# A change to a kernel

A Trainium2 kernel in Tile for eight cores. Each change is traced through the code before it is run; then its result is given, and at the end why.

## The inputs

From the reference program:

~~~python
kernel_name = 'mk_xattn_seq_d2_seqx_r4_47969e'
~~~

The reference program's inputs, by name, type and shape, before any split over the cores:

~~~text
x: bfloat16 [8, 256, 320]
ctx_768: bfloat16 [8, 77, 192]
L0_xattn_Wq: bfloat16 [320, 320]
L0_xattn_Wk: bfloat16 [192, 320]
L0_xattn_Wv: bfloat16 [192, 320]
L0_xattn_Wq_ca: bfloat16 [4, 320]
L0_xattn_Wk_ca: bfloat16 [192, 320]
L0_xattn_Wv_ca: bfloat16 [192, 320]
L0_xattn_Wout: bfloat16 [320, 320]
L0_xattn_b_out: bfloat16 [320]
L1_xattn_Wq: bfloat16 [320, 320]
L1_xattn_Wk: bfloat16 [192, 320]
L1_xattn_Wv: bfloat16 [192, 320]
L1_xattn_Wo: bfloat16 [320, 320]
L1_xattn_bo: bfloat16 [320]
~~~

## The kernel

This version passes the check below. Parts that the changes do not touch are left out, as marked.

~~~python
import math
import ml_dtypes
import numpy as np
from concourse import masks, mybir
from concourse.engine_type import EngineType
from concourse.libnrt import PhysicalAddress, get_dma_mask_from_physical, logical_to_physical_core_id
BF = mybir.dt.bfloat16
F32 = mybir.dt.float32
U32 = mybir.dt.uint32
AF = mybir.ActivationFunctionType
OP = mybir.AluOpType
AX = mybir.AxisListType
N0, N1, N2 = 10, 2, 2
# ... lines 14 to 16 left out
C_M8, C_SEL, C_MROW, C_S4, C_RS, C_W = 0, 24, 29, 30, 34, 290
def _consts():
    c = np.zeros((128, C_W), np.float32)
    p = np.arange(128)
    for k in range(3):
        for h in range(8):
            c[:, C_M8 + 8 * k + h] = ((128 * k + p) // 40 == h) & (128 * k + p < 320)
    for r in range(5):
        c[:, C_SEL + r] = p % 32 == r
    c[:, C_MROW] = p % 32 == 8
    for g in range(4):
        c[32 * g + 4, C_S4 + g] = 1.0
    for j in range(2):
        for g in range(4):
            for t in range(4):
                c[73 + t, C_RS + 128 * j + 32 * g + 4 * j + t] = 1.0
    idx = np.linspace(0, 191, 256).astype(np.int64)
    e = np.zeros((128, 2, 256), np.float32)
    for q in range(256):
        e[idx[q] % 128, idx[q] // 128, q] = 1.0
    return c.astype(ml_dtypes.bfloat16), e.astype(ml_dtypes.bfloat16)
def kernel(tc, ins, outs):
    nc = tc.nc
    out = outs[0]
    PE, ACT, DVE, POOL, SP = nc.tensor, nc.scalar, nc.vector, nc.gpsimd, nc.sync
    cnp, enp = _consts()
    cdram = nc.inline_tensor(cnp, name="kconst")
    edram = nc.inline_tensor(enp, name="kexpand")
    R40 = 1.0 / math.sqrt(40.0)
    with tc.sbuf_pool(name="sb", bufs=1) as sb, \
            tc.psum_pool(name="pM", bufs=5) as pM, \
            tc.psum_pool(name="pA", bufs=2) as pA, \
            tc.psum_pool(name="pT", bufs=1) as pT:
        def S(shape, name, dt=BF):
            return sb.tile(shape, dt, name=name)
        def tM(name, shape):
            return pM.tile(shape, F32, name=name, tag="M")
        def tA(name, shape):
            return pA.tile(shape, F32, name=name, tag="A")
        def tT(name, shape):
            return pT.tile(shape, BF, name=name, tag="T")
        xq = S([128, 2, 384], "xq")
        ctxn = S([77, 192], "ctxn")
        cst = S([128, C_W], "cst")
        idt = S([128, 128], "idt")
        ex = S([128, 2, 256], "ex")
        wqca = S([4, 384], "wqca")
        wq, wout = S([128, 3, 384], "wq"), S([128, 3, 384], "wout")
        wq1, wo1 = S([128, 3, 320], "wq1"), S([128, 3, 320], "wo1")
        wk, wv = S([96, 2, 320], "wk"), S([96, 2, 320], "wv")
        wk1, wv1 = S([96, 2, 320], "wk1"), S([96, 2, 320], "wv1")
        wkca, wvca = S([96, 2, 384], "wkca"), S([96, 2, 384], "wvca")
        w2 = S([33, 384], "w2")
        bo33 = S([33, 320], "bo33")
        warm = S([128, 256], "warm")
        DVE.memset(warm[:], 0.0)
        DVE.memset(xq[:, :, 320:384], 0.0)
        masks.make_identity(nc, idt[:])
        SP.dma_start(out=xq[:, :, 0:320], in_=ins["x"][0].rearrange("(t p) d -> p t d", p=128))
        ACT.dma_start(out=cst[:], in_=cdram[:, :])
        ACT.dma_start(out=ctxn[:], in_=ins["ctx_768"][0])
        SP.dma_start(out=wqca[:, 0:320], in_=ins["L0_xattn_Wq_ca"][:, :])
        ACT.preload_act_table_set("exp_and_others")
        def ld320(eng, t, name):
            eng.dma_start(out=t[:, 0:2, 0:320], in_=ins[name][0:256, :].rearrange("(c p) d -> p c d", p=128))
            eng.dma_start(out=t[0:64, 2, 0:320], in_=ins[name][256:320, :])
        def ld192(eng, t, name):
            eng.dma_start(out=t[:, :, 0:320], in_=ins[name].rearrange("(c p) d -> p c d", p=96))
        ld320(SP, wq, "L0_xattn_Wq")
        ld192(SP, wk, "L0_xattn_Wk")
        ld192(SP, wkca, "L0_xattn_Wk_ca")
        ld192(SP, wv, "L0_xattn_Wv")
        ld320(SP, wout, "L0_xattn_Wout")
        ld192(SP, wvca, "L0_xattn_Wv_ca")
        SP.dma_start(out=w2[32:33, 0:320], in_=ins["L0_xattn_b_out"][:].unsqueeze(0))
        SP.dma_start(out=ex[:], in_=edram[:, :, :])
        ld192(SP, wk1, "L1_xattn_Wk")
        ld320(SP, wq1, "L1_xattn_Wq")
        ld192(SP, wv1, "L1_xattn_Wv")
        ld320(SP, wo1, "L1_xattn_Wo")
        SP.dma_start(out=bo33[32:33, :], in_=ins["L1_xattn_bo"][:].unsqueeze(0))
# ... lines 98 to 122 stand in the diff
        m1pad = S([128, 2, 128], "m1pad")
# ... lines 124 to 303 stand in the diff
            DVE.tensor_tensor(out=tm[:], in0=po[:, :, 0:32], in1=rz[:].unsqueeze(2).to_broadcast([n, 8, 32]), op=OP.mult)
            s2 = S([n, 32], f"s2{s}", F32)
            DVE.tensor_reduce(out=s2[:], in_=tm[:].rearrange("p h j -> p j h"), axis=AX.X, op=OP.add)
            m2 = S([n, 8], f"m2{s}", F32)
# ... lines 308 to 461 stand in the diff
                for arm in tc.SwitchCoreId([EngineType.Pool], n=128):
                    r = arm.logical % 8
                    base = arm.logical - r
                    if r == 0:
                        tot = 0
                        for s in range(1, 8):
                            src = logical_to_physical_core_id(base + s, arm.node_id_4)
                            tot += bin(get_dma_mask_from_physical(src, int(arm))).count("1")
                        if t == 0:
                            cc.wait_entry_barrier(synchronizes=[])
                        cc.wait_inc(recv, tot, acquire=[every[:, t]])
                    else:
                        dst_ = logical_to_physical_core_id(base, arm.node_id_4)
                        pa = PhysicalAddress.from_phys(dst_, node_id=arm.node_id_4)
                        cc.remote_dma(every[:, t, r - 1, :], fin[:, t, :], remote_sem=recv, pid=pa.pnc, routing_id=arm.pa.rid,
                                      dma_engine_mask=get_dma_mask_from_physical(int(arm), dst_))
        for t in range(2):
            SP.dma_start(out=od[t, :, 0, :], in_=fin[:, t, :])
            SP.dma_start(out=od[t, :, 1:8, :], in_=every[:, t])
~~~

## The check

Each version is built for the chip and then run in the instruction-level simulator with its race detector on. The run must end, and the outputs must be finite and agree with the reference within bounds. A version can fail by a data race, a semaphore race, a deadlock, NaN or inf, wrong values, a read of memory that it has not written, or a refusal by the build. The simulator fills memory that was never written with NaN and refuses most reads of bytes that still belong to an earlier tile. Tile gives a tile its slot at its first write; tiles of one tag take their slots in the order in which the code first writes them, while other ready work may be reordered; a deadlock over slots is found when the kernel is built. The race detector takes semaphore waits and drains, with what follows from them, as order. Queue order serves between TensorE's matmuls and transposes, except in the row-tile case below; on another engine it does not order a compute instruction's write after an earlier compute instruction's read, whatever the distance. It also counts as data races, when nothing orders them, two engines on one PSUM bank and 32-partition quadrant, reads included; two matmuls from different row tiles of one tiling mode into one bank and quadrant; and two Pool instructions in which different Q7 cores both read or both write the same 16 partitions, the cores being counted from each operand's start partition. A wait on an engine's compute instruction covers its earlier compute instructions. Most reads of SBUF or PSUM bytes last written under another tensor's name are refused, padding included.

## Change 1, to the kernel above

~~~diff
--- before.py
+++ after.py
@@ -98,25 +98,13 @@
         def zero(eng, ap):
             eng.memset(ap.bitcast(U32), 0)
         wqcablk = S([128, 3, 128], "wqcablk")
-        zero(DVE, wqcablk[:])
-        DVE.memset(wqca[:, 320:384], 0.0)
         mpad = S([128, 3, 128], "mpad")
-        zero(DVE, mpad[:])
         wqp = S([128, 3, 8, 64], "wqp")
-        zero(POOL, wq[64:128, 2, :])
-        zero(POOL, wq[:, :, 320:384])
-        zero(DVE, wqp[:])
         wkp = S([96, 2, 8, 64], "wkp")
-        zero(DVE, wkp[:])
-        POOL.memset(wkca[:, :, 320:384], 0.0)
         m0pad = S([128, 2, 128], "m0pad")
-        zero(POOL, m0pad[:])
         v0x = S([73, 8, 41], "v0x")
-        POOL.memset(v0x[:], 1.0)
         g2blk = S([128, 3, 8, 32], "g2blk")
-        zero(POOL, g2blk[:])
         xg = S([128, 2, 8, 33], "xg")
-        POOL.memset(xg[:, :, :, 32:33], 1.0)
         wk1p = S([96, 2, 20, 32], "wk1p")
         wq1p = S([128, 3, 20, 32], "wq1p")
         v1x = S([77, 20, 17], "v1x")
@@ -124,180 +112,193 @@
         hsn = S([128, 2, 384], "hsn")
         on = S([128, 2, 384], "on")
         p2t = S([33, 256], "p2t")
+        k1m = S([128, 4, 77], "k1m")
+        every = S([128, 2, 7, 320], "every")
         xt = S([128, 3, 256], "xt")
         u = S([128, 256], "u")
         ca1a = S([128, 2, 192], "ca1a")
         ctxt = S([96, 2, 77], "ctxt")
         wqt = S([128, 3, 320], "wqt")
-        pw = tM("pwarm", [128, 256])
+        g2s = S([128, 3, 32], "g2s")
+        k0p = S([128, 4, 73], "k0p")
+        k1p = S([128, 5, 77], "k1p")
+        q0t = S([128, 2, 4, 128], "q0t")
+        ca2A, ca2B = S([128, 2, 128], "ca2A"), S([128, 2, 64], "ca2B")
+        ecA, ecB = S([128, 4, 2, 2, 128], "ecA"), S([128, 4, 2, 2, 64], "ecB")
+        mt0, mt1 = S([128, 2, 128], "mt0"), S([128, 2, 128], "mt1")
+        e0 = S([73, 2, 2, 4, 128], "e0")
+        hst = S([128, 3, 2, 128], "hst")
+        x1t = S([128, 3, 2, 128], "x1t")
+        q1t = S([128, 2, 5, 128], "q1t")
+        e1 = S([77, 2, 4, 5, 128], "e1")
+        ot = S([128, 3, 2, 128], "ot")
+        fin = S([128, 2, 320], "fin")
+        T = {}
+        zero(DVE, wqcablk[:])
+        DVE.memset(wqca[:, 320:384], 0.0)
+        zero(DVE, mpad[:])
+        zero(DVE, wqp[:])
+        zero(DVE, wkp[:])
+        zero(POOL, wq[64:128, 2, :])
+        zero(POOL, wq[:, :, 320:384])
+        POOL.memset(wkca[:, :, 320:384], 0.0)
+        zero(POOL, g2blk[:])
+        zero(POOL, m0pad[:])
+        POOL.memset(v0x[:], 1.0)
+        POOL.memset(xg[:, :, :, 32:33], 1.0)
         def busy(n, src):
             for _ in range(n):
                 PE.matmul(pw[:], lhsT=src, rhs=warm[:], start=True, stop=True)
-        with tc.manual_schedule(engines={EngineType.PE}):
-            busy(N0, warm[:, 0:128])
-            pt = tT("ptx", [128, 2, 3, 128])
-            for t in range(2):
-                for c in range(3):
-                    PE.transpose(pt[:, t, c, :], xq[:, t, 128 * c:128 * c + 128], idt[:])
-            for t in range(2):
-                DVE.tensor_copy(out=xt[:, :, 128 * t:128 * t + 128], in_=pt[:, t])
-            pwc = tA("pwqca", [128, 3, 4])
-            for c in range(3):
-                PE.matmul(pwc[:, c, :], lhsT=wqca[:, 128 * c:128 * c + 128], rhs=idt[0:4, 0:4], start=True, stop=True)
-            pr = tA("pca", [128, 2, 192])
-            for j in range(2):
-                PE.matmul(pr[:, j, :], lhsT=cst[0:77, C_RS + 128 * j:C_RS + 128 * j + 128], rhs=ctxn[:], start=True, stop=True)
-            ACT.copy(out=ca1a[:], in_=pr[:])
+        def U_blk():
             for c in range(3):
                 DVE.tensor_tensor(
                     out=wqcablk[:, c, :].rearrange("p (g w) -> p g w", g=4)[:, :, 0:8].rearrange("p g (j t) -> p g j t", j=2),
-                    in0=pwc[:, c, :].unsqueeze(1).unsqueeze(1).to_broadcast([128, 4, 2, 4]),
+                    in0=T["pwc"][:, c, :].unsqueeze(1).unsqueeze(1).to_broadcast([128, 4, 2, 4]),
                     in1=cst[:, C_M8 + 8 * c:C_M8 + 8 * c + 8].rearrange("p (g j) -> p g j", j=2).unsqueeze(3).to_broadcast([128, 4, 2, 4]),
                     op=OP.mult)
-            busy(N1, xq[:, 0, 0:128])
-            pu = tA("pu", [128, 256])
-            for c in range(3):
-                PE.matmul(pu[:], lhsT=wqcablk[:, c, :], rhs=xt[:, c, :], start=c == 0, stop=c == 2)
-            DVE.tensor_scalar(out=u[:], in0=pu[:], scalar1=R40, scalar2=cst[:, C_MROW:C_MROW + 1], op0=OP.mult, op1=OP.add)
-            pc = tA("pctx", [96, 2, 77])
-            for k in range(2):
-                PE.matmul(pc[:, k, :], lhsT=ctxn[:, 96 * k:96 * k + 96], rhs=idt[0:77, 0:77], start=True, stop=True)
-            ACT.copy(out=wqp[:, :, :, 0:40], in_=wq[:, :, 0:320].rearrange("p c (h d) -> p c h d", h=8))
-            ACT.copy(out=ctxt[:], in_=pc[:])
-            busy(N2, xq[:, 0, 0:128])
-            ptw = tT("ptw", [128, 3, 320])
-            for co in range(3):
-                for ci in range(3):
-                    n = 128 if ci < 2 else 64
-                    PE.transpose(ptw[:, co, 128 * ci:128 * ci + n], wq[0:n, ci, 128 * co:128 * co + 128], idt[0:n, 0:n])
-            ACT.copy(out=wqt[:], in_=ptw[:])
-        tl = [tM("pc1", [128, 2, 256]) for _ in range(4)]
-        for j in range(2):
-            for g in range(4):
-                PE.matmul(tl[g][:, j, :], lhsT=ca1a[32 * g:32 * g + 32, j, 0:128], rhs=u[32 * g:32 * g + 32, :],
-                          start=True, stop=True, tile_position=(32 * g, 0))
-        for g in range(4):
-            DVE.tensor_reduce(out=mpad[:, 0:2, 32 * g + 8], in_=tl[g][:], axis=AX.X, op=OP.max, negate=True)
-        tl = [tM("pc1b", [128, 256]) for _ in range(4)]
-        for j in range(2):
-            for g in range(4):
-                PE.matmul(tl[g][64 * j:64 * j + 64, :], lhsT=ca1a[32 * g:32 * g + 32, j, 128:192], rhs=u[32 * g:32 * g + 32, :],
+        def ptw(co):
+            if co == 0:
+                T["ptw"] = tT("ptw", [128, 3, 320])
+            for ci in range(3):
+                n = 128 if ci < 2 else 64
+                PE.transpose(T["ptw"][:, co, 128 * ci:128 * ci + n], wq[0:n, ci, 128 * co:128 * co + 128], idt[0:n, 0:n])
+        def pc1():
+            T["pc1"] = [tM("pc1", [128, 2, 256]) for _ in range(4)]
+            for j in range(2):
+                for g in range(4):
+                    PE.matmul(T["pc1"][g][:, j, :], lhsT=ca1a[32 * g:32 * g + 32, j, 0:128], rhs=u[32 * g:32 * g + 32, :],
+                              start=True, stop=True, tile_position=(32 * g, 0))
+        def redA(g):
+            DVE.tensor_reduce(out=mpad[:, 0:2, 32 * g + 8], in_=T["pc1"][g][:], axis=AX.X, op=OP.max, negate=True)
+        def pc1b(g):
+            T["pc1b", g] = tM("pc1b", [128, 256])
+            for j in range(2):
+                PE.matmul(T["pc1b", g][64 * j:64 * j + 64, :], lhsT=ca1a[32 * g:32 * g + 32, j, 128:192], rhs=u[32 * g:32 * g + 32, :],
                           start=True, stop=True, tile_position=(32 * g, 64 * j))
-        for g in range(4):
-            DVE.tensor_reduce(out=mpad[:, 2, 32 * g + 8:32 * g + 9], in_=tl[g][:], axis=AX.X, op=OP.max, negate=True)
-        POOL.tensor_copy(out=wkp[:, :, :, 0:40], in_=wk[:].rearrange("p c (h d) -> p c h d", h=8))
-        def headmask(name, w):
-            pk = tA("p" + name, [128, 3, 4])
+        def redB(g):
+            DVE.tensor_reduce(out=mpad[:, 2, 32 * g + 8:32 * g + 9], in_=T["pc1b", g][:], axis=AX.X, op=OP.max, negate=True)
+        def pca2(s):
+            n, c0 = (128, 0) if s == 0 else (64, 128)
+            pr2 = T["pca2", s] = tA("pca2", [128, 2, n])
+            for j in range(2):
+                PE.matmul(pr2[:, j, :], lhsT=cst[0:77, C_RS + 128 * j:C_RS + 128 * j + 128], rhs=ctxn[:, c0:c0 + n], start=j == 0, stop=False)
+            for j in range(2):
+                PE.matmul(pr2[:, j, :], lhsT=mpad[:, j if s == 0 else 2, :],
+                          rhs=idt[:] if s == 0 else idt[:, 64 * j:64 * j + 64], start=False, stop=j == 1)
+        def pc2(s, gs):
+            n, ca = (128, ca2A) if s == 0 else (64, ca2B)
+            for g in gs:
+                T["pc2", s, g] = tM("pc2", [128, 2, 2 * n])
+            for kt in range(2):
+                for g in gs:
+                    PE.matmul(T["pc2", s, g][:, kt, :], lhsT=u[32 * g:32 * g + 32, 128 * kt:128 * kt + 128],
+                              rhs=ca[32 * g:32 * g + 32, :, :], start=True, stop=True, tile_position=(32 * g, 0))
+        def exp2(s, g):
+            ec = ecA if s == 0 else ecB
+            ACT.activation(out=ec[:, g].rearrange("p k j c -> p k (j c)"), in_=T["pc2", s, g][:], func=AF.Exp)
+        def head4(name, w):
+            pk = T[name] = tA("p" + name, [128, 3, 4])
             for c in range(3):
                 for k in range(2):
                     PE.matmul(pk[:, c, :], lhsT=w[:, k, 128 * c:128 * c + 128], rhs=ctxt[:, k, 73:77], start=k == 0, stop=k == 1)
+        def headblk(name):
             o = S([128, 3, 32], name)
             sk = S([128, 3, 4], "s" + name)
-            ACT.copy(out=sk[:], in_=pk[:])
+            ACT.copy(out=sk[:], in_=T[name][:])
             POOL.tensor_tensor(
                 out=o[:].rearrange("p c (h t) -> p c h t", h=8),
                 in0=sk[:].unsqueeze(2).to_broadcast([128, 3, 8, 4]),
                 in1=cst[:, C_M8:C_M8 + 24].rearrange("p (c h) -> p c h", h=8).unsqueeze(3).to_broadcast([128, 3, 8, 4]),
                 op=OP.mult)
             return o
-        q0t = S([128, 2, 4, 128], "q0t")
-        def q0(t):
-            pq = tA("pq0", [128, 4, 128])
+        def pk0():
+            T["pk0"] = tA("pk0", [128, 4, 73])
             for c in range(4):
+                for k in range(2):
+                    PE.matmul(T["pk0"][:, c, :], lhsT=wkp[:, k, 2 * c:2 * c + 2, :], rhs=ctxt[:, k, 0:73], start=k == 0, stop=k == 1)
+        def pq0(t, cs):
+            if cs[0] == 0:
+                T["pq0", t] = tA("pq0", [128, 4, 128])
+            for c in cs:
                 for k in range(3):
-                    PE.matmul(pq[:, c, :], lhsT=wqp[:, k, 2 * c:2 * c + 2, :], rhs=xt[:, k, 128 * t:128 * t + 128], start=k == 0, stop=k == 2)
-            ACT.copy(out=q0t[:, t], in_=pq[:])
-        k2blk = headmask("k2blk", wkca)
-        q0(0)
-        pk0 = tA("pk0", [128, 4, 73])
-        for c in range(4):
+                    PE.matmul(T["pq0", t][:, c, :], lhsT=wqp[:, k, 2 * c:2 * c + 2, :], rhs=xt[:, k, 128 * t:128 * t + 128], start=k == 0, stop=k == 2)
+        def pg2(k2blk):
+            pg = T["pg"] = tA("pg2", [128, 3, 32])
+            for ci in range(3):
+                n = 128 if ci < 2 else 64
+                for co in range(3):
+                    PE.matmul(pg[0:n, ci, :], lhsT=wqt[:, co, 128 * ci:128 * ci + n], rhs=k2blk[:, co, :], start=co == 0, stop=co == 2)
+        def g2():
+            pg = T["pg"]
+            ACT.mul(out=g2s[:, 0:2], in_=pg[:, 0:2, :], mul=R40)
+            ACT.mul(out=g2s[0:64, 2], in_=pg[0:64, 2, :], mul=R40)
+            for c, (h0, n) in enumerate(((0, 4), (3, 4), (6, 2))):
+                r = 128 if c < 2 else 64
+                POOL.tensor_tensor(
+                    out=g2blk[0:r, c, h0:h0 + n, :],
+                    in0=g2s[0:r, c, :].unsqueeze(1).to_broadcast([r, n, 32]),
+                    in1=cst[0:r, C_M8 + 8 * c + h0:C_M8 + 8 * c + h0 + n].unsqueeze(2).to_broadcast([r, n, 32]),
+                    op=OP.mult)
+        def pxg(kt):
+            T["pxg", kt] = tA("pxg", [128, 8, 32])
+            for c in range(3):
+                PE.matmul(T["pxg", kt][:], lhsT=xt[:, c, 128 * kt:128 * kt + 128], rhs=g2blk[:, c], start=c == 0, stop=c == 2)
+        def pv0():
+            T["pv0"] = tA("pv0", [73, 320])
             for k in range(2):
-                PE.matmul(pk0[:, c, :], lhsT=wkp[:, k, 2 * c:2 * c + 2, :], rhs=ctxt[:, k, 0:73], start=k == 0, stop=k == 1)
-        k0p = S([128, 4, 73], "k0p")
-        ACT.mul(out=k0p[:], in_=pk0[:], mul=R40)
-        pg = tA("pg2", [128, 3, 32])
-        for ci in range(3):
-            for co in range(3):
-                n = 128 if ci < 2 else 64
-                PE.matmul(pg[0:n, ci, :], lhsT=wqt[:, co, 128 * ci:128 * ci + n], rhs=k2blk[:, co, :], start=co == 0, stop=co == 2)
-        g2s = S([128, 3, 32], "g2s")
-        ACT.mul(out=g2s[:, 0:2], in_=pg[:, 0:2, :], mul=R40)
-        ACT.mul(out=g2s[0:64, 2], in_=pg[0:64, 2, :], mul=R40)
-        for c, (h0, n) in enumerate(((0, 4), (3, 4), (6, 2))):
-            r = 128 if c < 2 else 64
-            POOL.tensor_tensor(
-                out=g2blk[0:r, c, h0:h0 + n, :],
-                in0=g2s[0:r, c, :].unsqueeze(1).to_broadcast([r, n, 32]),
-                in1=cst[0:r, C_M8 + 8 * c + h0:C_M8 + 8 * c + h0 + n].unsqueeze(2).to_broadcast([r, n, 32]),
-                op=OP.mult)
-        q0(1)
-        def ca2nd(name, sl, n, c0):
-            pr2 = tA(name, [128, 2, n])
-            for j in range(2):
-                PE.matmul(pr2[:, j, :], lhsT=cst[0:77, C_RS + 128 * j:C_RS + 128 * j + 128], rhs=ctxn[:, c0:c0 + n], start=j == 0, stop=False)
-            for j in range(2):
-                PE.matmul(pr2[:, j, :], lhsT=mpad[:, j if sl == 0 else 2, :],
-                          rhs=idt[:] if sl == 0 else idt[:, 64 * j:64 * j + 64], start=False, stop=j == 1)
-            o = S([128, 2, n], name + "s")
-            ACT.copy(out=o[:], in_=pr2[:])
-            return o
-        def ca_exp(name, ca, n, ec):
-            tl = [tM(name, [128, 2, 2 * n]) for _ in range(4)]
-            for kt in range(2):
-                for g in range(4):
-                    PE.matmul(tl[g][:, kt, :], lhsT=u[32 * g:32 * g + 32, 128 * kt:128 * kt + 128],
-                              rhs=ca[32 * g:32 * g + 32, :, :], start=True, stop=True, tile_position=(32 * g, 0))
-            for g in range(4):
-                ACT.activation(out=ec[:, g].rearrange("p k j c -> p k (j c)"), in_=tl[g][:], func=AF.Exp)
-        ecA = S([128, 4, 2, 2, 128], "ecA")
-        ecB = S([128, 4, 2, 2, 64], "ecB")
-        ca_exp("pc2", ca2nd("pca2A", 0, 128, 0), 128, ecA)
-        mt0 = S([128, 2, 128], "mt0")
-        def l0max(t):
-            ps = [tM("ps0", [128, 4, 73]) for _ in range(2)]
+                PE.matmul(T["pv0"][:], lhsT=ctxt[:, k, 0:73], rhs=wv[:, k, :], start=k == 0, stop=k == 1)
+        def ps0(t):
+            T["ps0", t] = [tM("ps0", [128, 4, 73]) for _ in range(2)]
             for c in range(4):
                 for j in range(2):
-                    PE.matmul(ps[j][:, c, :], lhsT=q0t[64 * j:64 * j + 64, t, c, :], rhs=k0p[64 * j:64 * j + 64, c, :],
+                    PE.matmul(T["ps0", t][j][:, c, :], lhsT=q0t[64 * j:64 * j + 64, t, c, :], rhs=k0p[64 * j:64 * j + 64, c, :],
                               start=True, stop=True, tile_position=(64 * j, 0))
+        def red0(t, j):
+            DVE.tensor_reduce(out=m0pad[:, t, 32 * j:32 * j + 4], in_=T["ps0", t][j][:], axis=AX.X, op=OP.max, negate=True)
+        def mT(pad, t):
+            T["mt"] = tT("ptm", [128, 128])
+            PE.transpose(T["mt"][:], pad[:, t, :], idt[:])
+        def mTc(dst, t):
+            DVE.tensor_copy(out=dst[:, t, :], in_=T["mt"][:])
+        def pe0(t):
+            ps = T["pe0", t] = [tM("pe0", [73, 4, 128]) for _ in range(2)]
+            for c in range(4):
+                for j in range(2):
+                    PE.matmul(ps[j][:, c, :], lhsT=k0p[64 * j:64 * j + 64, c, :], rhs=q0t[64 * j:64 * j + 64, t, c, :],
+                              start=c == 0, stop=False, tile_position=(64 * j, 0))
+        def pe0m(t):
+            ps = T["pe0", t]
+            for c in range(4):
+                for j in range(2):
+                    PE.matmul(ps[j][:, c, :], lhsT=cst[32 * j:32 * j + 32, C_SEL + c:C_SEL + c + 1].to_broadcast([32, 73]),
+                              rhs=mt0[32 * j:32 * j + 32, t, :], start=False, stop=c == 3, tile_position=(32 * j, 0))
+        def exp0(t, j):
+            ACT.activation(out=e0[:, t, j], in_=T["pe0", t][j][:], func=AF.Exp)
+        def po0(t):
+            po = T["po0", t] = tA("po0", [128, 8, 41])
             for j in range(2):
-                DVE.tensor_reduce(out=m0pad[:, t, 32 * j:32 * j + 4], in_=ps[j][:], axis=AX.X, op=OP.max, negate=True)
-            ptm = tT("ptm0", [128, 128])
-            PE.transpose(ptm[:], m0pad[:, t, :], idt[:])
-            DVE.tensor_copy(out=mt0[:, t, :], in_=ptm[:])
-        l0max(0)
-        for kt in range(2):
-            px = tA("pxg", [128, 8, 32])
-            for c in range(3):
-                PE.matmul(px[:], lhsT=xt[:, c, 128 * kt:128 * kt + 128], rhs=g2blk[:, c], start=c == 0, stop=c == 2)
-            ACT.copy(out=xg[:, kt, :, 0:32], in_=px[:])
-        ca_exp("pc2b", ca2nd("pca2B", 1, 64, 128), 64, ecB)
-        l0max(1)
-        pv0 = tA("pv0", [73, 320])
-        for k in range(2):
-            PE.matmul(pv0[:], lhsT=ctxt[:, k, 0:73], rhs=wv[:, k, :], start=k == 0, stop=k == 1)
-        ACT.copy(out=v0x[:, :, 0:40], in_=pv0[:].rearrange("p (h d) -> p h d", h=8))
-        POOL.memset(wvca[:, :, 320:384], 0.0)
-        zero(POOL, wout[64:128, 2, :])
-        POOL.memset(wout[:, :, 320:384], 0.0)
-        POOL.memset(w2[32:33, 320:384], 0.0)
-        POOL.memset(hsn[:, :, 320:384], 0.0)
-        POOL.memset(p2t[32:33, :], 1.0)
-        zero(POOL, wk1p[:])
-        POOL.tensor_copy(out=wk1p[:, :, :, 0:16], in_=wk1[:].rearrange("p c (h d) -> p c h d", h=20))
-        zero(POOL, wq1p[:])
-        POOL.tensor_copy(out=wq1p[:, 0:2, :, 0:16], in_=wq1[:, 0:2, :].rearrange("p c (h d) -> p c h d", h=20))
-        POOL.tensor_copy(out=wq1p[0:64, 2, :, 0:16], in_=wq1[0:64, 2, :].rearrange("p (h d) -> p h d", h=20))
-        POOL.memset(v1x[:], 1.0)
-        zero(POOL, m1pad[:])
-        POOL.memset(bo33[0:32, :], 0.0)
-        zero(POOL, wo1[64:128, 2, :])
-        POOL.memset(on[:, :, 320:384], 0.0)
-        every = S([128, 2, 7, 320], "every")
-        def ca2(s, ec, n):
-            po = tA("poz", [n, 8, 33])
+                for c in range(4):
+                    PE.matmul(po[:, 2 * c + j, :], lhsT=e0[:, t, j, c, :], rhs=v0x[:, 2 * c + j, :], start=True, stop=True)
+        def nrm0(t):
+            r0 = S([128, 8], f"r0_{t}", F32)
+            DVE.reciprocal(r0[:], T["po0", t][:, :, 40])
+            DVE.tensor_tensor(out=hsn[:, t, 0:320].rearrange("p (h d) -> p h d", h=8), in0=T["po0", t][:, :, 0:40],
+                              in1=r0[:].unsqueeze(2).to_broadcast([128, 8, 40]), op=OP.mult)
+        def pth(t):
+            T["pth"] = tT("pth", [128, 3, 128])
+            for c in range(3):
+                PE.transpose(T["pth"][:, c, :], hsn[:, t, 128 * c:128 * c + 128], idt[:])
+        def hstc(t):
+            DVE.tensor_copy(out=hst[:, :, t, :], in_=T["pth"][:])
+        def poz(s):
+            ec, n = (ecA, 128) if s == 0 else (ecB, 64)
+            T["poz", s] = tA("poz", [n, 8, 33])
             for h in range(8):
                 for kt in range(2):
-                    PE.matmul(po[:, h, :], lhsT=ec[:, h // 2, kt, h % 2, :], rhs=xg[:, kt, h, :], start=kt == 0, stop=kt == 1)
+                    PE.matmul(T["poz", s][:, h, :], lhsT=ec[:, h // 2, kt, h % 2, :], rhs=xg[:, kt, h, :], start=kt == 0, stop=kt == 1)
+        def sm_a(s):
+            n = 128 if s == 0 else 64
+            po = T["poz", s]
             rz = S([n, 8], f"rz{s}", F32)
             DVE.reciprocal(rz[:], po[:, :, 32])
             tm = S([n, 8, 32], f"tm{s}", F32)
@@ -308,154 +309,317 @@
             s2v = s2[:].rearrange("p (h t) -> p h t", t=4)
             DVE.tensor_reduce(out=m2[:], in_=s2v, axis=AX.X, op=OP.max)
             DVE.tensor_tensor(out=s2v, in0=s2v, in1=m2[:].unsqueeze(2).to_broadcast([n, 8, 4]), op=OP.subtract)
-            e2 = S([n, 8, 4], f"e2{s}", F32)
-            ACT.activation(out=e2[:], in_=s2v, func=AF.Exp)
+            T["e2", s] = S([n, 8, 4], f"e2{s}", F32)
+            T["s2v", s] = s2v
+        def sm_e(s):
+            ACT.activation(out=T["e2", s][:], in_=T["s2v", s], func=AF.Exp)
+        def sm_b(s):
+            n = 128 if s == 0 else 64
             d2 = S([n, 8], f"d2{s}", F32)
+            e2 = T["e2", s]
             DVE.tensor_reduce(out=d2[:], in_=e2[:], axis=AX.X, op=OP.add)
             DVE.reciprocal(d2[:], d2[:])
-            pp = S([n, 32], f"p2{s}")
+            pp = T["p2", s] = S([n, 32], f"p2{s}")
             DVE.tensor_tensor(out=pp[:].rearrange("p (h t) -> p h t", t=4), in0=e2[:],
                               in1=d2[:].unsqueeze(2).to_broadcast([n, 8, 4]), op=OP.mult)
-            return pp
-        e0 = S([73, 2, 2, 4, 128], "e0")
-        hst = S([128, 3, 2, 128], "hst")
-        def l0exp(t):
-            ps = [tM("pe0", [73, 4, 128]) for _ in range(2)]
-            for c in range(4):
-                for j in range(2):
-                    PE.matmul(ps[j][:, c, :], lhsT=k0p[64 * j:64 * j + 64, c, :], rhs=q0t[64 * j:64 * j + 64, t, c, :],
-                              start=c == 0, stop=False, tile_position=(64 * j, 0))
-            for c in range(4):
-                for j in range(2):
-                    PE.matmul(ps[j][:, c, :], lhsT=cst[32 * j:32 * j + 32, C_SEL + c:C_SEL + c + 1].to_broadcast([32, 73]),
-                              rhs=mt0[32 * j:32 * j + 32, t, :], start=False, stop=c == 3, tile_position=(32 * j, 0))
-            for j in range(2):
-                ACT.activation(out=e0[:, t, j], in_=ps[j][:], func=AF.Exp)
-        def l0pv(t):
-            po = tA("po0", [128, 8, 41])
-            for h in range(8):
-                PE.matmul(po[:, h, :], lhsT=e0[:, t, h % 2, h // 2, :], rhs=v0x[:, h, :], start=True, stop=True)
-            r0 = S([128, 8], f"r0_{t}", F32)
-            DVE.reciprocal(r0[:], po[:, :, 40])
-            DVE.tensor_tensor(out=hsn[:, t, 0:320].rearrange("p (h d) -> p h d", h=8), in0=po[:, :, 0:40],
-                              in1=r0[:].unsqueeze(2).to_broadcast([128, 8, 40]), op=OP.mult)
-            pth = tT("pth", [128, 3, 128])
-            for c in range(3):
-                PE.transpose(pth[:, c, :], hsn[:, t, 128 * c:128 * c + 128], idt[:])
-            DVE.tensor_copy(out=hst[:, :, t, :], in_=pth[:])
-        l0exp(0)
-        p2 = [ca2(0, ecA, 128)]
-        l0exp(1)
-        l0pv(0)
-        p2.append(ca2(1, ecB, 64))
-        v2blk = headmask("v2blk", wvca)
-        pw2 = tA("pw2", [32, 384])
-        for c in range(3):
-            PE.matmul(pw2[:], lhsT=v2blk[:, c, :], rhs=wout[:, c, :], start=c == 0, stop=c == 2)
-        ACT.copy(out=w2[0:32, :], in_=pw2[:])
-        l0pv(1)
-        pk1 = tA("pk1", [128, 5, 77])
-        for g in range(5):
+        def pw2(v2blk):
+            T["pw2"] = tA("pw2", [32, 384])
+            for c in range(3):
+                PE.matmul(T["pw2"][:], lhsT=v2blk[:, c, :], rhs=wout[:, c, :], start=c == 0, stop=c == 2)
+        def pk1():
+            T["pk1"] = tA("pk1", [128, 5, 77])
+            for g in range(5):
+                for k in range(2):
+                    PE.matmul(T["pk1"][:, g, :], lhsT=wk1p[:, k, 4 * g:4 * g + 4, :], rhs=ctxt[:, k, :], start=k == 0, stop=k == 1)
+        def pv1():
+            T["pv1"] = tA("pv1", [77, 320])
             for k in range(2):
-                PE.matmul(pk1[:, g, :], lhsT=wk1p[:, k, 4 * g:4 * g + 4, :], rhs=ctxt[:, k, :], start=k == 0, stop=k == 1)
-        k1p = S([128, 5, 77], "k1p")
-        ACT.mul(out=k1p[:], in_=pk1[:], mul=0.25)
-        k1m = S([128, 4, 77], "k1m")
-        POOL.memset(k1m[:], 0.0)
-        for g in range(4):
-            POOL.tensor_copy(out=k1m[32 * g:32 * g + 32, g, :], in_=k1p[32 * g:32 * g + 32, 4, :])
-        pv1 = tA("pv1", [77, 320])
-        for k in range(2):
-            PE.matmul(pv1[:], lhsT=ctxt[:, k, :], rhs=wv1[:, k, :], start=k == 0, stop=k == 1)
-        ACT.copy(out=v1x[:, :, 0:16], in_=pv1[:].rearrange("p (h d) -> p h d", h=20))
-        x1t = S([128, 3, 2, 128], "x1t")
-        q1t = S([128, 2, 5, 128], "q1t")
-        mt1 = S([128, 2, 128], "mt1")
-        e1 = S([77, 2, 4, 5, 128], "e1")
-        ot = S([128, 3, 2, 128], "ot")
-        fin = S([128, 2, 320], "fin")
-        def l1q(t):
-            pp2 = tA("pp2", [32, 128])
-            PE.matmul(pp2[:], lhsT=p2[0][:], rhs=ex[:, 0, 128 * t:128 * t + 128], start=True, stop=t == 0)
+                PE.matmul(T["pv1"][:], lhsT=ctxt[:, k, :], rhs=wv1[:, k, :], start=k == 0, stop=k == 1)
+        def pp2(t):
+            p = T["pp2"] = tA("pp2", [32, 128])
+            PE.matmul(p[:], lhsT=T["p2", 0][:], rhs=ex[:, 0, 128 * t:128 * t + 128], start=True, stop=t == 0)
             if t == 1:
-                PE.matmul(pp2[:], lhsT=p2[1][:], rhs=ex[0:64, 1, 128:256], start=False, stop=True)
-            ACT.copy(out=p2t[0:32, 128 * t:128 * t + 128], in_=pp2[:])
-            px = tA("px1", [128, 3, 128])
+                PE.matmul(p[:], lhsT=T["p2", 1][:], rhs=ex[0:64, 1, 128:256], start=False, stop=True)
+        def p2c(t):
+            ACT.copy(out=p2t[0:32, 128 * t:128 * t + 128], in_=T["pp2"][:])
+        def px1(t):
+            px = T["px1", t] = tA("px1", [128, 3, 128])
             for c in range(3):
                 PE.matmul(px[:, c, :], lhsT=idt[:], rhs=xt[:, c, 128 * t:128 * t + 128], start=c == 0, stop=False)
+            for c in range(3):
                 for k in range(3):
                     PE.matmul(px[:, c, :], lhsT=wout[:, k, 128 * c:128 * c + 128], rhs=hst[:, k, t, :], start=False, stop=False)
-            for c in range(3):
-                PE.matmul(px[:, c, :], lhsT=w2[:, 128 * c:128 * c + 128], rhs=p2t[:, 128 * t:128 * t + 128], start=False, stop=c == 2)
-            ACT.copy(out=x1t[:, :, t, :], in_=px[:])
-            pq = [tA("pq1", [128, 3, 128]) for _ in range(2)]
+        def px1w(t):
+            for c in range(3):
+                PE.matmul(T["px1", t][:, c, :], lhsT=w2[:, 128 * c:128 * c + 128], rhs=p2t[:, 128 * t:128 * t + 128], start=False, stop=c == 2)
+        def x1c(t):
+            ACT.copy(out=x1t[:, :, t, :], in_=T["px1", t][:])
+        def pq1(t):
+            pq = T["pq1", t] = [tA("pq1", [128, 3, 128]) for _ in range(2)]
             for g in range(5):
                 for k in range(3):
                     PE.matmul(pq[g // 3][:, g % 3, :], lhsT=wq1p[:, k, 4 * g:4 * g + 4, :], rhs=x1t[:, k, t, :], start=k == 0, stop=k == 2)
-            ACT.copy(out=q1t[:, t, 0:3, :], in_=pq[0][:])
-            DVE.tensor_copy(out=q1t[:, t, 3:5, :], in_=pq[1][:, 0:2, :])
-        def l1max(t):
-            tl = [tM("ps1", [128, 5, 77]) for _ in range(4)]
+        def q1c(t):
+            ACT.copy(out=q1t[:, t, 0:3, :], in_=T["pq1", t][0][:])
+            DVE.tensor_copy(out=q1t[:, t, 3:5, :], in_=T["pq1", t][1][:, 0:2, :])
+        def ps1(t, gs):
+            for g in gs:
+                T["ps1", t, g] = tM("ps1", [128, 5, 77])
             for c in range(5):
-                for g in range(4):
-                    PE.matmul(tl[g][:, c, :], lhsT=q1t[32 * g:32 * g + 32, t, c, :], rhs=k1p[32 * g:32 * g + 32, c, :],
+                for g in gs:
+                    PE.matmul(T["ps1", t, g][:, c, :], lhsT=q1t[32 * g:32 * g + 32, t, c, :], rhs=k1p[32 * g:32 * g + 32, c, :],
                               start=True, stop=True, tile_position=(32 * g, 0))
-            for g in range(4):
-                DVE.tensor_reduce(out=m1pad[:, t, 32 * g:32 * g + 5], in_=tl[g][:], axis=AX.X, op=OP.max, negate=True)
-            ptm = tT("ptm1", [128, 128])
-            PE.transpose(ptm[:], m1pad[:, t, :], idt[:])
-            DVE.tensor_copy(out=mt1[:, t, :], in_=ptm[:])
-        def l1exp(t):
-            tl = [tM("pe1", [77, 4, 128]) for _ in range(4)]
+        def red1(t, g):
+            DVE.tensor_reduce(out=m1pad[:, t, 32 * g:32 * g + 5], in_=T["ps1", t, g][:], axis=AX.X, op=OP.max, negate=True)
+        def pe1(t, g):
+            tl = T["pe1", t, g] = tM("pe1", [77, 4, 128])
             for c in range(4):
-                for g in range(4):
-                    PE.matmul(tl[g][:, c, :], lhsT=k1p[32 * g:32 * g + 32, c, :], rhs=q1t[32 * g:32 * g + 32, t, c, :],
-                              start=c == 0, stop=False, tile_position=(32 * g, 0))
+                PE.matmul(tl[:, c, :], lhsT=k1p[32 * g:32 * g + 32, c, :], rhs=q1t[32 * g:32 * g + 32, t, c, :],
+                          start=c == 0, stop=False, tile_position=(32 * g, 0))
             for c in range(4):
-                for g in range(4):
-                    PE.matmul(tl[g][:, c, :], lhsT=cst[32 * g:32 * g + 32, C_SEL + c:C_SEL + c + 1].to_broadcast([32, 77]),
-                              rhs=mt1[32 * g:32 * g + 32, t, :], start=False, stop=c == 3, tile_position=(32 * g, 0))
-            for g in range(4):
-                ACT.activation(out=e1[:, t, g, 0:4, :], in_=tl[g][:], func=AF.Exp)
-            tz = tA("pe1z", [77, 4, 128])
+                PE.matmul(tl[:, c, :], lhsT=cst[32 * g:32 * g + 32, C_SEL + c:C_SEL + c + 1].to_broadcast([32, 77]),
+                          rhs=mt1[32 * g:32 * g + 32, t, :], start=False, stop=c == 3, tile_position=(32 * g, 0))
+        def exp1(t, g):
+            ACT.activation(out=e1[:, t, g, 0:4, :], in_=T["pe1", t, g][:], func=AF.Exp)
+        def pez(t):
+            tz = T["pez", t] = tA("pe1z", [77, 4, 128])
             for g in range(4):
                 PE.matmul(tz[:, g, :], lhsT=k1m[:, g, :], rhs=q1t[:, t, 4, :], start=g == 0, stop=False)
-            for g in range(4):
-                PE.matmul(tz[:, g, :], lhsT=cst[:, C_S4 + g:C_S4 + g + 1].to_broadcast([128, 77]), rhs=mt1[:, t, :], start=False, stop=g == 3)
-            ACT.activation(out=e1[:, t, :, 4, :], in_=tz[:], func=AF.Exp)
-        def l1out(t):
-            po = tA("po1", [128, 20, 17])
-            for g in range(4):
-                for c in range(5):
-                    h = 4 * c + g
-                    PE.matmul(po[:, h, :], lhsT=e1[:, t, g, c, :], rhs=v1x[:, h, :], start=True, stop=True)
-            r1 = S([128, 20], f"r1_{t}", F32)
-            DVE.reciprocal(r1[:], po[:, :, 16])
-            DVE.tensor_tensor(out=on[:, t, 0:320].rearrange("p (h d) -> p h d", h=20), in0=po[:, :, 0:16],
-                              in1=r1[:].unsqueeze(2).to_broadcast([128, 20, 16]), op=OP.mult)
-            pto = tT("pto", [128, 3, 128])
-            for c in range(3):
-                PE.transpose(pto[:, c, :], on[:, t, 128 * c:128 * c + 128], idt[:])
-            DVE.tensor_copy(out=ot[:, :, t, :], in_=pto[:])
-            pf = tA("pf", [128, 320])
-            PE.matmul(pf[:], lhsT=p2t[:, 128 * t:128 * t + 128], rhs=bo33[:], start=True, stop=False)
+        def pezm(t):
+            for g in range(4):
+                PE.matmul(T["pez", t][:, g, :], lhsT=cst[:, C_S4 + g:C_S4 + g + 1].to_broadcast([128, 77]), rhs=mt1[:, t, :], start=False, stop=g == 3)
+        def expz(t):
+            ACT.activation(out=e1[:, t, :, 4, :], in_=T["pez", t][:], func=AF.Exp)
+        def po1(t, gs):
+            if gs[0] == 0:
+                T["po1", t] = tA("po1", [128, 16, 17])
+            for g in gs:
+                for c in range(4):
+                    PE.matmul(T["po1", t][:, 4 * c + g, :], lhsT=e1[:, t, g, c, :], rhs=v1x[:, 4 * c + g, :], start=True, stop=True)
+        def po1z(t):
+            T["po1z", t] = tA("po1z", [128, 4, 17])
+            for g in range(4):
+                PE.matmul(T["po1z", t][:, g, :], lhsT=e1[:, t, g, 4, :], rhs=v1x[:, 16 + g, :], start=True, stop=True)
+        def nrm1(t):
+            r1 = S([128, 16], f"r1_{t}", F32)
+            DVE.reciprocal(r1[:], T["po1", t][:, :, 16])
+            DVE.tensor_tensor(out=on[:, t, 0:256].rearrange("p (h d) -> p h d", h=16), in0=T["po1", t][:, :, 0:16],
+                              in1=r1[:].unsqueeze(2).to_broadcast([128, 16, 16]), op=OP.mult)
+        def nrm1z(t):
+            r1 = S([128, 4], f"r1z_{t}", F32)
+            DVE.reciprocal(r1[:], T["po1z", t][:, :, 16])
+            DVE.tensor_tensor(out=on[:, t, 256:320].rearrange("p (h d) -> p h d", h=4), in0=T["po1z", t][:, :, 0:16],
+                              in1=r1[:].unsqueeze(2).to_broadcast([128, 4, 16]), op=OP.mult)
+        def pto(t):
+            T["pto", t] = tT("pto", [128, 2, 128])
+            for c in range(2):
+                PE.transpose(T["pto", t][:, c, :], on[:, t, 128 * c:128 * c + 128], idt[:])
+            DVE.tensor_copy(out=ot[:, 0:2, t, :], in_=T["pto", t][:])
+        def ptoz(t):
+            T["ptoz", t] = tT("ptoz", [128, 128])
+            PE.transpose(T["ptoz", t][:], on[:, t, 256:384], idt[:])
+            DVE.tensor_copy(out=ot[:, 2, t, :], in_=T["ptoz", t][:])
+        def pf(t):
+            p = T["pf", t] = tA("pf", [128, 320])
+            PE.matmul(p[:], lhsT=p2t[:, 128 * t:128 * t + 128], rhs=bo33[:], start=True, stop=False)
             for c in range(3):
                 n = 128 if c < 2 else 64
-                PE.matmul(pf[:, 128 * c:128 * c + n], lhsT=x1t[:, c, t, :], rhs=idt[:, 0:n], start=False, stop=False)
-            for k in range(3):
-                PE.matmul(pf[:], lhsT=ot[:, k, t, :], rhs=wo1[:, k, :], start=False, stop=k == 2)
-            DVE.tensor_copy(out=fin[:, t, :], in_=pf[:])
-        l1q(0)
-        l1max(0)
-        l1q(1)
-        l1max(1)
-        l1exp(0)
-        l1out(0)
-        l1exp(1)
-        l1out(1)
+                PE.matmul(p[:, 128 * c:128 * c + n], lhsT=x1t[:, c, t, :], rhs=idt[:, 0:n], start=False, stop=False)
+        def pfo(t, ks):
+            for k in ks:
+                PE.matmul(T["pf", t][:], lhsT=ot[:, k, t, :], rhs=wo1[:, k, :], start=False, stop=k == 2)
+        def finc(t):
+            ACT.copy(out=fin[:, t, 0:160], in_=T["pf", t][:, 0:160])
+            DVE.tensor_copy(out=fin[:, t, 160:320], in_=T["pf", t][:, 160:320])
+        with tc.manual_schedule(engines={EngineType.PE, EngineType.Activation, EngineType.DVE, EngineType.Pool}):
+            pw = tM("pwarm", [128, 256])
+            busy(N0, warm[:, 0:128])
+            pt = tT("ptx", [128, 2, 3, 128])
+            for t in range(2):
+                for c in range(3):
+                    PE.transpose(pt[:, t, c, :], xq[:, t, 128 * c:128 * c + 128], idt[:])
+            for t in range(2):
+                DVE.tensor_copy(out=xt[:, :, 128 * t:128 * t + 128], in_=pt[:, t])
+            T["pwc"] = tA("pwqca", [128, 3, 4])
+            for c in range(3):
+                PE.matmul(T["pwc"][:, c, :], lhsT=wqca[:, 128 * c:128 * c + 128], rhs=idt[0:4, 0:4], start=True, stop=True)
+            pr = tA("pca", [128, 2, 192])
+            for j in range(2):
+                PE.matmul(pr[:, j, :], lhsT=cst[0:77, C_RS + 128 * j:C_RS + 128 * j + 128], rhs=ctxn[:], start=True, stop=True)
+            U_blk()
+            ACT.copy(out=ca1a[:], in_=pr[:])
+            busy(N1, xq[:, 0, 0:128])
+            pu = tA("pu", [128, 256])
+            for c in range(3):
+                PE.matmul(pu[:], lhsT=wqcablk[:, c, :], rhs=xt[:, c, :], start=c == 0, stop=c == 2)
+            DVE.tensor_scalar(out=u[:], in0=pu[:], scalar1=R40, scalar2=cst[:, C_MROW:C_MROW + 1], op0=OP.mult, op1=OP.add)
+            pc = tA("pctx", [96, 2, 77])
+            for k in range(2):
+                PE.matmul(pc[:, k, :], lhsT=ctxn[:, 96 * k:96 * k + 96], rhs=idt[0:77, 0:77], start=True, stop=True)
+            ACT.copy(out=ctxt[:], in_=pc[:])
+            ACT.copy(out=wqp[:, :, :, 0:40], in_=wq[:, :, 0:320].rearrange("p c (h d) -> p c h d", h=8))
+            POOL.tensor_copy(out=wkp[:, :, :, 0:40], in_=wk[:].rearrange("p c (h d) -> p c h d", h=8))
+            ptw(0)
+            ptw(1)
+            pc1()
+            for g in range(4):
+                redA(g)
+            ptw(2)
+            ACT.copy(out=wqt[:], in_=T["ptw"][:])
+            head4("k2blk", wkca)
+            k2blk = headblk("k2blk")
+            pc1b(0)
+            pq0(0, range(4))
+            ACT.copy(out=q0t[:, 0], in_=T["pq0", 0][:])
+            pc1b(1)
+            pk0()
+            ACT.mul(out=k0p[:], in_=T["pk0"][:], mul=R40)
+            pc1b(2)
+            pg2(k2blk)
+            g2()
+            POOL.memset(wvca[:, :, 320:384], 0.0)
+            zero(POOL, wout[64:128, 2, :])
+            POOL.memset(wout[:, :, 320:384], 0.0)
+            POOL.memset(w2[32:33, 320:384], 0.0)
+            POOL.memset(hsn[:, :, 320:384], 0.0)
+            zero(POOL, wk1p[:])
+            POOL.tensor_copy(out=wk1p[:, :, :, 0:16], in_=wk1[:].rearrange("p c (h d) -> p c h d", h=20))
+            zero(POOL, wq1p[:])
+            POOL.tensor_copy(out=wq1p[:, 0:2, :, 0:16], in_=wq1[:, 0:2, :].rearrange("p c (h d) -> p c h d", h=20))
+            POOL.tensor_copy(out=wq1p[0:64, 2, :, 0:16], in_=wq1[0:64, 2, :].rearrange("p (h d) -> p h d", h=20))
+            POOL.memset(p2t[32:33, :], 1.0)
+            POOL.memset(v1x[:], 1.0)
+            zero(POOL, m1pad[:])
+            POOL.memset(bo33[0:32, :], 0.0)
+            zero(POOL, wo1[64:128, 2, :])
+            POOL.memset(on[:, :, 320:384], 0.0)
+            POOL.memset(k1m[:], 0.0)
+            pc1b(3)
+            for g in range(4):
+                redB(g)
+            pv0()
+            ACT.copy(out=v0x[:, :, 0:40], in_=T["pv0"][:].rearrange("p (h d) -> p h d", h=8))
+            pca2(0)
+            ACT.copy(out=ca2A[:], in_=T["pca2", 0][:])
+            pq0(1, range(4))
+            DVE.tensor_copy(out=q0t[:, 1], in_=T["pq0", 1][:])
+            pc2(0, (0, 1))
+            exp2(0, 0)
+            exp2(0, 1)
+            pc2(0, (2, 3))
+            pca2(1)
+            ACT.copy(out=ca2B[:], in_=T["pca2", 1][:])
+            exp2(0, 2)
+            exp2(0, 3)
+            ps0(0)
+            red0(0, 0)
+            red0(0, 1)
+            for kt in range(2):
+                pxg(kt)
+                DVE.tensor_copy(out=xg[:, kt, :, 0:32], in_=T["pxg", kt][:])
+            pc2(1, (0, 1))
+            pc2(1, (2, 3))
+            for g in range(4):
+                exp2(1, g)
+            mT(m0pad, 0)
+            mTc(mt0, 0)
+            ps0(1)
+            red0(1, 0)
+            red0(1, 1)
+            poz(0)
+            pe0(0)
+            pe0m(0)
+            exp0(0, 0)
+            exp0(0, 1)
+            sm_a(0)
+            mT(m0pad, 1)
+            mTc(mt0, 1)
+            poz(1)
+            pe0(1)
+            pe0m(1)
+            sm_e(0)
+            exp0(1, 0)
+            exp0(1, 1)
+            sm_b(0)
+            po0(0)
+            nrm0(0)
+            sm_a(1)
+            sm_e(1)
+            pth(0)
+            hstc(0)
+            head4("v2blk", wvca)
+            v2blk = headblk("v2blk")
+            pk1()
+            ACT.mul(out=k1p[:], in_=T["pk1"][:], mul=0.25)
+            for g in range(4):
+                POOL.tensor_copy(out=k1m[32 * g:32 * g + 32, g, :], in_=k1p[32 * g:32 * g + 32, 4, :])
+            for t in range(2):
+                zero(POOL, every[:, t])
+            pw2(v2blk)
+            ACT.copy(out=w2[0:32, :], in_=T["pw2"][:])
+            po0(1)
+            nrm0(1)
+            pp2(0)
+            p2c(0)
+            px1(0)
+            px1w(0)
+            x1c(0)
+            pth(1)
+            hstc(1)
+            sm_b(1)
+            pq1(0)
+            q1c(0)
+            pv1()
+            ACT.copy(out=v1x[:, :, 0:16], in_=T["pv1"][:].rearrange("p (h d) -> p h d", h=20))
+            ps1(0, range(4))
+            for g in range(4):
+                red1(0, g)
+            pp2(1)
+            p2c(1)
+            px1(1)
+            px1w(1)
+            x1c(1)
+            mT(m1pad, 0)
+            mTc(mt1, 0)
+            pq1(1)
+            q1c(1)
+            for g in range(4):
+                ps1(1, (g,))
+                red1(1, g)
+            pez(0)
+            pezm(0)
+            for g in range(4):
+                pe1(0, g)
+                exp1(0, g)
+            expz(0)
+            mT(m1pad, 1)
+            mTc(mt1, 1)
+            pez(1)
+            pezm(1)
+            po1(0, range(4))
+            nrm1(0)
+            for g in range(4):
+                pe1(1, g)
+                exp1(1, g)
+            expz(1)
+            po1z(0)
+            nrm1z(0)
+            pto(0)
+            pf(0)
+            ptoz(0)
+            pfo(0, range(3))
+            finc(0)
+            po1(1, range(4))
+            nrm1(1)
+            pto(1)
+            po1z(1)
+            nrm1z(1)
+            pf(1)
+            pfo(1, range(2))
+            ptoz(1)
+            pfo(1, (2,))
+            finc(1)
         od = out.rearrange("r (t p) d -> t p r d", p=128)
-        for t in range(2):
-            POOL.memset(every[:, t].bitcast(U32), 0)
         with tc.collective(replica_groups=[list(range(8))], shared_outs=[every[:]], sems=2) as cc:
             for t in range(2):
                 recv = cc.sems[t]
~~~

### Trace

1. Hunks, in order.
 - Hunk 1: the memsets of `wqcablk`, `wqca`, `mpad`, `wq`, `wqp`, `wkp`, `wkca`, `m0pad`, `v0x`, `g2blk`, `xg` leave their declarations.
 - Hunk 2, first part: `k1m`, `every` and most SBUF tiles are declared early, a dict `T` carries PSUM tiles, and the memsets return as a block. The straight code becomes small functions on tags M (5), A (2), T (1).
 - Hunks 2 and 3, functions: `sm_a/sm_e/sm_b` split `ca2`. `po1` splits into `po1` [128,16,17] and `po1z` [128,4,17], `pto` into `pto` and `ptoz`. `finc` reads `pf` from ACT and DVE.
 - Hunk 3, end: `tc.manual_schedule` now covers PE, Activation, DVE and Pool. `every` is zeroed mid-block instead of just before the collective.

2. Memsets. Is anything used before its fill? The block from `zero(DVE, wqcablk[:])` to `POOL.memset(xg[:, :, :, 32:33], 1.0)` restores all thirteen removed fills, ahead of the manual block. The later Pool group fills `wvca`, `wout`, `w2`, `hsn`, `wk1p`, `wq1p`, `p2t`, `v1x`, `m1pad`, `bo33`, `wo1`, `on`, `k1m`. Their first readers, among them `head4("v2blk", wvca)`, `pth(0)`, `pk1()`, `pq1(0)`, `po1` and `pf`, are all traced later. `ACT.copy(out=v1x...)` and the `k1m` copies follow their memsets too. Closed.

3. With four engines in program order, a slot cycle arises only when a tile's first write precedes, in code order, the last access of the tile it must replace. Tag A, two slots:
 - `pwqca`, `pca`; `pu` needs `U_blk()`, written before it; `pctx` needs the `ca1a` copy, before it.
 - `k2blk` takes `pu`'s slot after `tensor_scalar`; `pq0(0)` takes `pctx`'s after the `ctxt` copy; `pk0` follows the `sk` copy; `pg2` follows the `q0t` copy; `pv0` follows `ACT.mul(out=k0p...)`; `pca2(0)` follows `g2()`; `pq0(1)` follows the `v0x` copy; `pca2(1)` follows the `ca2A` copy.
 - Middle: `pxg(0)` follows the DVE `q0t` copy, `pxg(1)` the `ca2B` copy. `poz(0)` and `poz(1)` follow the `xg` copies. `po0(0)` follows `sm_a(0)`, and the `v2blk` tile follows `sm_a(1)`. `pk1` follows `nrm0(0)`.
 - `pw2`, `po0(1)`, `pp2(0)`, `px1(0)` follow `headblk`, `ACT.mul` to `k1p`, the `w2` copy and `nrm0(1)`. The two `pq1(0)` tiles need both slots: `p2c(0)` and `x1c(0)` precede. `pv1`, `pp2(1)`, `px1(1)`, the `pq1(1)` pair likewise.
 - Last: `pez(0)`, `pez(1)` replace the `pq1(1)` pair after `q1c(1)`. `po1(0)` needs `expz(0)`, before it. `po1z(0)` needs `nrm1(0)` or `expz(1)`, both before it. `pf(0)` follows `nrm1(0)`; `po1(1)` follows `nrm1z(0)`; `po1z(1)` follows `finc(0)`; `pf(1)` follows `nrm1(1)`. No cycle on A.

4. Tag M, five slots. `pwarm` plus four `pc1` fill all five. `pc1b(0)` takes the `pwarm` slot, whose last use is `busy(N1...)`; `pc1b(1..3)` take slots freed by `redA`. At `pc2(0,(0,1))` four `pc1b` tiles have been reduced by `redB(0..3)` earlier. At `pc2(0,(2,3))` two plus two are live. `ps0(0)` needs two: one is free and `exp2(0,0)` has been written. `pc2(1,...)` holds four after `red0(0,*)`. `ps0(1)`, `pe0(0)`, `pe0(1)`, `ps1`, `pe1` each follow enough `exp`/`red` calls. Tag T, one slot: `ptx`, `ptw`, `mT`, `mT`, `pth`, `pth`, `mT`, `mT`, `pto`, `ptoz`, `pto`, `ptoz`, and every copy out stands between. Three pools take 5+2+1 = 8 banks. No deadlock found.

5. Is there a use of a `T` entry ahead of its creation, or a data dependency on a later line? `pp2(1)` reads `T["p2", 1]`, made in `sm_b(1)`, which stands after `hstc(1)` and before it. `sm_b(1)` needs `sm_e(1)`, earlier. `px1(1)` needs `hstc(1)`, earlier. `pez(0)` needs `k1m`, copied before `pw2`, and `mt1[:,0]` is copied before it. `pp2(0)` uses only slot 0 of `ex`: queries 0 to 127 map to at most 95. Closed.

6. Accumulation flags. `px1` reorders: three `idt` matmuls with `start=c == 0`, then the nine `wout` ones. The first clears the bank's bits, c=1 and c=2 overwrite at clear bits, and later ones add; the Trainium skill's PSUM page permits one `first_mm` per bank with disjoint columns. `pfo(1, range(2))` then `pfo(1, (2,))` keeps `start=False`, with stop on k=2. The `pez` calls finish their bank before other work starts in it. Shapes: 16*17 = 272, 4*17 = 68, 8*41 = 328 fp32, all under 512.

7. Split heads. `po1` index `4*c+g`, c<4, covers heads 0 to 15 into `on[...,0:256]`. `po1z` index g uses `v1x[:, 16 + g, :]` and `e1[..., 4, :]` into 256:320. `pto` transposes chunks 0 and 1, `ptoz` takes 256:384 whose tail is memset. `ot` is whole before `pfo` k=2. Values agree.

8. Row tiles in one bank. `pc1b(g)` writes one tile with row position 32g and column positions 0 and 64: one row tile, different quadrants. `pe1(t, g)` uses only row 32g per tile. `pc2`, `ps1` have one tile per g. `pe0` uses row 64j and `pe0m` row 32j, in different tiling modes. No pair of the counted kind.

9. `finc`: `ACT.copy(... T["pf", t][:, 0:160])` and `DVE.tensor_copy(... [:, 160:320])` read one bank and the same four quadrants from two engines. The skill's PSUM page says two reads collide even at disjoint columns. Does anything order them? They are accesses of one PSUM tile, and the framework serializes any same-bank pair of two engines within a tensor. The pair therefore gets a semaphore wait, with DVE after ACT. Elsewhere `q1c` splits over two tiles, in two banks.

10. Pool overlaps on different cores. `k1m` memset (start 0) and the copies (start 32g) write the same bytes with different cores. The bytes overlap in one tile, so a tracked write-after-write wait follows, at greater distance now. `wq` and `wout` pairs (start 64 against 0) are tracked alike. No operand of a Pool instruction lies in PSUM: `g2` and `headblk` pass through `g2s` and `sk` by ACT.

11. `every`: zeroed by `zero(POOL, every[:, t])` before `tc.collective(... shared_outs=[every[:]] ...)`, under the same name and with the same bytes. The write is earlier than before and still ahead of the collective's entry; the `wait_inc`, `remote_dma` and `od` lines are untouched. `fin` gets both halves from `finc` before it is sent.

12. Space: the tiles are largely renamed or moved; the only growth is `r1z_t`, a few dozen bytes, so no sum is needed.

13. Weighing: no slot cycle, no unwritten read, no flag or head mismatch. The riskiest new access is the ACT and DVE pair on `pf` in `finc`, closed by same-bank serialization within a tile. Next is the one-slot T order, closed by each copy standing before the next transpose. The forecast is a pass.

Verdict before the run: it passes the check (chance of passing: 84 in 100).

### Result

The version passed the check.

## Why change 1 passed

A near version produced NaN or inf:

~~~text
concourse.bass_interp.WorkerFailure: Worker process crashed during simulation: 1 (exit code 1), 2 (exit code 1), 3 (exit code 1), 4 (exit code 1), 5 (exit code 1), 6 (exit code 1), 7 (exit code 1), 8 (exit code 1)
Worker 1 raised bass_rust.NonfiniteError: pth_558 has 8192 nan elements, 16.666666666666664%
(The other workers' errors are in this exception's `raised`, and on stderr.)
~~~

From that version to this one:

~~~diff
--- before.py
+++ after.py
@@ -478,4 +478,21 @@
             pg2(k2blk)
             g2()
+            POOL.memset(wvca[:, :, 320:384], 0.0)
+            zero(POOL, wout[64:128, 2, :])
+            POOL.memset(wout[:, :, 320:384], 0.0)
+            POOL.memset(w2[32:33, 320:384], 0.0)
+            POOL.memset(hsn[:, :, 320:384], 0.0)
+            zero(POOL, wk1p[:])
+            POOL.tensor_copy(out=wk1p[:, :, :, 0:16], in_=wk1[:].rearrange("p c (h d) -> p c h d", h=20))
+            zero(POOL, wq1p[:])
+            POOL.tensor_copy(out=wq1p[:, 0:2, :, 0:16], in_=wq1[:, 0:2, :].rearrange("p c (h d) -> p c h d", h=20))
+            POOL.tensor_copy(out=wq1p[0:64, 2, :, 0:16], in_=wq1[0:64, 2, :].rearrange("p (h d) -> p h d", h=20))
+            POOL.memset(p2t[32:33, :], 1.0)
+            POOL.memset(v1x[:], 1.0)
+            zero(POOL, m1pad[:])
+            POOL.memset(bo33[0:32, :], 0.0)
+            zero(POOL, wo1[64:128, 2, :])
+            POOL.memset(on[:, :, 320:384], 0.0)
+            POOL.memset(k1m[:], 0.0)
             pc1b(3)
             for g in range(4):
@@ -531,21 +548,4 @@
             pth(0)
             hstc(0)
-            POOL.memset(wvca[:, :, 320:384], 0.0)
-            zero(POOL, wout[64:128, 2, :])
-            POOL.memset(wout[:, :, 320:384], 0.0)
-            POOL.memset(w2[32:33, 320:384], 0.0)
-            POOL.memset(hsn[:, :, 320:384], 0.0)
-            zero(POOL, wk1p[:])
-            POOL.tensor_copy(out=wk1p[:, :, :, 0:16], in_=wk1[:].rearrange("p c (h d) -> p c h d", h=20))
-            zero(POOL, wq1p[:])
-            POOL.tensor_copy(out=wq1p[:, 0:2, :, 0:16], in_=wq1[:, 0:2, :].rearrange("p c (h d) -> p c h d", h=20))
-            POOL.tensor_copy(out=wq1p[0:64, 2, :, 0:16], in_=wq1[0:64, 2, :].rearrange("p (h d) -> p h d", h=20))
-            POOL.memset(p2t[32:33, :], 1.0)
-            POOL.memset(v1x[:], 1.0)
-            zero(POOL, m1pad[:])
-            POOL.memset(bo33[0:32, :], 0.0)
-            zero(POOL, wo1[64:128, 2, :])
-            POOL.memset(on[:, :, 320:384], 0.0)
-            POOL.memset(k1m[:], 0.0)
             head4("v2blk", wvca)
             v2blk = headblk("v2blk")
~~~

The easiest place to break was the order in which the Pool fills are traced against their readers. `pth(0)` transposes `hsn[:, t, 128 * c:128 * c + 128]`. For c = 2 that is columns 256:384, while `nrm0` writes only 0:320. Columns 320:384 come solely from `POOL.memset(hsn[:, :, 320:384], 0.0)`, which here stands in the group right after `g2()`, well before `pth(0)`.

The near version put that group after `pth(0)` and `hstc(0)`. The framework derives dependencies from the order in which accesses are traced, so a later memset can only be a write after that read; nothing makes the transpose wait for it. The simulator's NaN fill then reached PSUM. The message fits exactly: `pth` holds 128·3·128 = 49152 elements, and 64 unwritten columns times 128 rows give 8192, which is 16.67%.

Of the moved fills, only the `hsn` one had a reader ahead of the group's later place: `head4("v2blk", wvca)`, `pk1()`, `pw2` and the rest still follow it. The original kernel was protected by tracing the same memset before `l0pv(0)`. The deciding rule comes from the code's trace order, the tracked dependencies and the message; the run shows nothing about the chip.

The trace in hindsight. The forecast was right. Step 2 decided it: it put the `hsn` fill ahead of `pth(0)`, the exact order whose reversal gave the near version's NaN. Step 2 is also false in a count, "restores all thirteen removed fills": twelve were removed and twelve return, two of them on `wq`. The code-order comparisons in steps 3 and 4 recount correctly. Step 12 calls `r1z_t` growth, yet `r1_t` shrinks from 20 columns to 16, the same four columns, so the payload does not grow. The result settles the doubts over slot cycles and over the ACT and DVE reads of `pf` in step 9, as far as the checker goes. Step 13 named `finc` as the riskiest access, while the near run broke on the `hsn` fill.

To carry over. When padding memsets are moved inside a manually scheduled kernel, list the first reader of each padded range, transposes of the last chunk included, and check that the memset is traced before it.
